# A change to a kernel

A Trainium2 kernel in Tile for eight cores. Each change is traced through the code before it is run; then its result is given, and at the end why.

## The inputs

From the reference program:

~~~python
kernel_name = 'mk_seq_preln_d2_jaxref_r8_9adbea'
~~~

The reference program's inputs, by name, type and shape, before any split over the cores:

~~~text
L0_attn_x: bfloat16 [8, 256, 128]
L0_attn_w_qkv: bfloat16 [384, 128]
L0_attn_w_out: bfloat16 [128, 128]
L0_ffn_w_gate_w: bfloat16 [128, 8]
L0_ffn_w_gate_b: bfloat16 [8]
L0_ffn_W1: bfloat16 [8, 128, 32]
L0_ffn_b1: bfloat16 [8, 32]
L0_ffn_W2: bfloat16 [8, 32, 128]
L0_ffn_b2: bfloat16 [8, 128]
L1_attn_w_kv_down: bfloat16 [128, 128]
L1_attn_w_kv_up: bfloat16 [128, 2048]
L1_attn_w_q: bfloat16 [128, 1024]
L1_attn_w_out: bfloat16 [1024, 128]
L1_ffn_w_in: bfloat16 [512, 128]
L1_ffn_w_out: bfloat16 [128, 256]
L1_ffn_w1: bfloat16 [512, 128]
L1_ffn_w2: bfloat16 [8, 128, 256]
L1_ffn_wg: bfloat16 [2, 128]
L1_ffn_we: bfloat16 [8, 128]
L1_ffn_gb: bfloat16 [2]
L1_ffn_eb: bfloat16 [8]
~~~

## The kernel

This version passes the check below.

~~~python
import ml_dtypes
import numpy as np
import concourse.bass as bass
import concourse.tile as tile
from concourse import bass_isa, mybir
F32 = mybir.dt.float32
BF16 = mybir.dt.bfloat16
I32 = mybir.dt.int32
ALU = mybir.AluOpType
ACT = mybir.ActivationFunctionType
AX = mybir.AxisListType
GROUPS = [list(range(8))]
NEG = -30000.0
def input_shard_spec():
    return {"L0_attn_x": (("core_a", "core_b", "hbm"), None, None)}
def _consts():
    p = np.arange(128)
    ident = np.eye(128)
    keep = (p[:, None] <= p[None, :]).astype(np.float64)
    neg = np.where(p[:, None] <= p[None, :], 0.0, -1e30)
    s = np.arange(256)
    w = np.where(s[:, None] > s[None, :], 1.0, 0.0) + np.where(s[:, None] == s[None, :], -512.0, 0.0)
    w0, w1 = w[0::2], w[1::2]
    bd = np.zeros((128, 16, 9))
    for h in range(16):
        bd[h * 8 : h * 8 + 8, h, :] = 1.0
    jm = np.zeros((128, 4))
    jm[p, (p // 8) % 4] = 1.0
    negkq = np.where(p[:, None] <= p[None, :], 0.0, NEG)
    parts = [ident, np.eye(128) - 1.0 / 128, jm, bd.reshape(128, 144), keep, neg, w0, w1, negkq]
    names = ["ident", "cen", "jm", "bd", "keep", "neg", "w0", "w1", "negkq"]
    offs, o = {}, 0
    for n, a in zip(names, parts):
        offs[n] = (o, a.shape[1])
        o += a.shape[1]
    return np.concatenate(parts, 1).astype(ml_dtypes.bfloat16), offs
def bc(ap, axis, n):
    a = ap.unsqueeze(axis)
    shape = list(a.shape)
    shape[axis] = n
    return a.broadcast_to(shape)
def kernel(tc: tile.TileContext, ins: dict, outs: list) -> None:
    nc = tc.nc
    out = outs[0]
    cdata, offs = _consts()
    V, S, P, T = nc.vector, nc.scalar, nc.gpsimd, nc.tensor
    with (
        tc.sbuf_pool(name="cst", bufs=1) as cst,
        tc.sbuf_pool(name="act", bufs=1) as sb,
        tc.sbuf_pool(name="work", bufs=2) as wk,
        tc.psum_pool(name="ps", bufs=6) as psp,
        tc.psum_pool(name="pt", bufs=2) as ptp,
    ):
        def ps(shape, name, dtype=F32):
            return psp.tile(shape, dtype, name=name, tag="ps")
        def pst(shape, name, dtype=F32):
            return ptp.tile(shape, dtype, name=name, tag="pt")
        def mm(o, l, r, start=True, stop=True):
            return T.matmul(o, l, r, start=start, stop=stop, skip_group_check=True)
        def load(eng, name, shape, src):
            t = cst.tile(shape, BF16, name=name)
            eng.dma_start(out=t[:], in_=src)
            return t
        blk = lambda a: a.rearrange("(i p) d -> p i d", p=128)
        xb = load(nc.sync, "xb", [128, 2, 128], ins["L0_attn_x"][0, :, :].rearrange("(p i) d -> p i d", i=2))
        cc_dram = nc.inline_tensor(cdata, name="kconsts")
        cb = cst.tile([128, cdata.shape[1]], BF16, name="cb")
        c1 = offs["keep"][0]
        nc.scalar.dma_start(out=cb[:, 0:c1], in_=cc_dram[:, 0:c1])
        wqkv = load(nc.sync, "wqkv", [128, 3, 128], blk(ins["L0_attn_w_qkv"][:, :]))
        nc.scalar.dma_start(out=cb[:, c1:], in_=cc_dram[:, c1:])
        wo0 = load(nc.sync, "wo0", [128, 128], ins["L0_attn_w_out"][:, :])
        wdn = load(nc.sync, "wdn", [128, 128], ins["L1_attn_w_kv_down"][:, :])
        wq = load(nc.sync, "wq", [128, 1024], ins["L1_attn_w_q"][:, :])
        wup = load(nc.sync, "wup", [128, 2048], ins["L1_attn_w_kv_up"][:, :])
        wg0 = load(nc.gpsimd, "wg0", [128, 8], ins["L0_ffn_w_gate_w"][:, :])
        gb0 = load(nc.gpsimd, "gb0", [128, 8], ins["L0_ffn_w_gate_b"][:].unsqueeze(0).broadcast_to([128, 8]))
        w1e = load(nc.gpsimd, "w1e", [128, 8, 32], ins["L0_ffn_W1"][:, :, :].rearrange("e d h -> d e h"))
        w2e = load(nc.gpsimd, "w2e", [128, 2, 128], blk(ins["L0_ffn_W2"][:, :, :].flatten_outer_dims()))
        b1b = load(nc.gpsimd, "b1b", [128, 2], ins["L0_ffn_b1"][:, :].flatten().rearrange("(j p) -> p j", p=128))
        b2e = load(nc.gpsimd, "b2e", [8, 128], ins["L0_ffn_b2"][:, :])
        wo1 = load(nc.sync, "wo1", [128, 8, 128], blk(ins["L1_attn_w_out"][:, :]))
        win = cst.tile([128, 8, 128], BF16, name="win")
        nc.sync.dma_start(out=win[:, 0:4], in_=blk(ins["L1_ffn_w_in"][:, :]))
        nc.sync.dma_start(out=win[:, 4:8], in_=blk(ins["L1_ffn_w1"][:, :]))
        wof = load(nc.sync, "wof", [128, 256], ins["L1_ffn_w_out"][:, :])
        w2f = load(nc.sync, "w2f", [128, 8, 256], ins["L1_ffn_w2"][:, :, :].rearrange("e d h -> d e h"))
        wge = cst.tile([10, 128], BF16, name="wge")
        nc.gpsimd.dma_start(out=wge[0:2], in_=ins["L1_ffn_wg"][:, :])
        nc.gpsimd.dma_start(out=wge[2:10], in_=ins["L1_ffn_we"][:, :])
        b10 = cst.tile([128, 10], BF16, name="b10")
        nc.gpsimd.dma_start(out=b10[:, 0:2], in_=ins["L1_ffn_gb"][:].unsqueeze(0).broadcast_to([128, 2]))
        nc.gpsimd.dma_start(out=b10[:, 2:10], in_=ins["L1_ffn_eb"][:].unsqueeze(0).broadcast_to([128, 8]))
        def c(name):
            o, n = offs[name]
            return cb[:, o : o + n]
        ident = c("ident")
        S.preload_act_table_set("natural_log_exp_and_others")
        ENG = {mybir.EngineType.PE, mybir.EngineType.DVE, mybir.EngineType.Activation, mybir.EngineType.Pool}
        eps = cst.tile([128, 1], F32, name="eps")
        V.memset(eps[:], 1e-5)
        ones = cst.tile([128, 1], BF16, name="ones")
        V.memset(ones[:], 1.0)
        ones32 = cst.tile([128, 1], F32, name="ones32")
        V.memset(ones32[:], 1.0)
        ident32 = cst.tile([128, 128], F32, name="ident32")
        jm = cst.tile([128, 4], F32, name="jm")
        def transposes(dst, srcs, eng, nrow=128):
            n = len(srcs)
            pt = pst([128, 8, 128], "ptr", BF16)
            for i, s_ in enumerate(srcs):
                T.transpose(pt[:, i, 0:nrow], s_, ident[0:nrow, 0:nrow])
            if eng is S:
                S.copy(dst, pt[:, 0:n, 0:nrow])
            else:
                eng.tensor_copy(dst, pt[:, 0:n, 0:nrow])
        def ln_tiles(nm):
            return [sb.tile([128, 2, k], F32, name=n + nm) for n, k in (("st", 6), ("mv", 2), ("rs", 1))]
        def ln_stats(xf, tiles):
            st, mv, rs = tiles
            for i in (0, 1):
                V.bn_stats(st[:, i, :], xf[i])
            for i in range(2):
                V.bn_aggr(mv[:, i, :], st[:, i, :])
            S.activation(rs[:], mv[:, :, 1:2], ACT.Ln, bias=eps[:])
            S.activation(rs[:], rs[:], ACT.Exp, scale=-0.5)
        def residual(x, xp, tiles):
            st, mv, rs = tiles
            for i in range(2):
                V.bn_stats(st[:, i, :], xp[i][:])
                S.copy(x[:, 1 - i, :], xp[1 - i][:])
            for i in range(2):
                V.bn_aggr(mv[:, i, :], st[:, i, :])
            S.activation(rs[:], mv[:, :, 1:2], ACT.Ln, bias=eps[:])
            S.activation(rs[:], rs[:], ACT.Exp, scale=-0.5)
        def ln_xn(xf, tiles):
            st, mv, rs = tiles
            xn = wk.tile([128, 2, 128], BF16, name="xn")
            for i in range(2):
                V.tensor_scalar(xn[:, i, :], xf[:, i, :], mv[:, i, 0:1], rs[:, i], ALU.subtract, ALU.mult)
            return xn
        def ln_T(xn, nm, split=True):
            xnT = sb.tile([128, 256], BF16, name="xnT_" + nm)
            xnTv = xnT[:].rearrange("d (p i) -> d i p", i=2)
            pts = [ps([128, 128], "ptx", BF16) for i in range(2)]
            for i in range(2):
                T.transpose(pts[i][:], xn[:, i, :], ident)
            for i in range(2):
                if i == 1 and split:
                    S.copy(xnTv[:, i, :], pts[i][:])
                else:
                    V.tensor_copy(xnTv[:, i, :], pts[i][:])
            return xnT
        def raw_logits(xf, x32, lp, w32):
            xp = ps([128, 2, 128], "xTp")
            for i in range(2):
                T.transpose(xp[:, i, :], xf[:, i, :], ident32[:])
            S.copy(x32[:], xp[:])
            for i in range(2):
                mm(lp[:, i, :], x32[:, i, :], w32, i == 0)
        P.tensor_copy(ident32[:], ident)
        b1f = cst.tile([128, 2], F32, name="b1f")
        va = sb.tile([128, 2, 16, 65], BF16, name="va")
        P.memset(va[:, :, :, 64:65], 1.0)
        v1 = sb.tile([128, 2, 16, 9], BF16, name="v1")
        P.memset(v1[:, :, :, 8:9], 1.0)
        wqkvT = cst.tile([128, 3, 128], BF16, name="wqkvT")
        wdo = cst.tile([128, 2, 128], BF16, name="wdo")
        wdT, wo0T = wdo[:, 0], wdo[:, 1]
        wqT = cst.tile([128, 8, 128], BF16, name="wqT")
        wdkT = cst.tile([128, 8, 128], BF16, name="wdkT")
        am = cst.tile([128, 8, 2, 128], BF16, name="am")
        wdv = cst.tile([128, 2, 512], BF16, name="wdv")
        wgc = cst.tile([128, 8], F32, name="wgc")
        with tc.manual_schedule(engines=ENG):
            V.tensor_copy(jm[:], c("jm"))
            wq_pt = pst([128, 3, 128], "ptr3", BF16)
            for i in range(3):
                T.transpose(wq_pt[:, i, :], wqkv[:, i, :], ident)
            lna = ln_tiles("a0")
            ln_stats([xb[:, 0, :], xb[:, 1, :]], lna)
            V.tensor_copy(wqkvT[:], wq_pt[:, 0:3, :])
            xn = ln_xn(xb, lna)
            xnT = ln_T(xn, "a0")
            qk_ps = ps([128, 2, 256], "qkps")
            for j in (1, 0):
                mm(qk_ps[:, j, :], wqkvT[:, j, :], xnT[:])
            kv_ps = ps([128, 2, 2, 128], "kvps")
            for i in range(2):
                mm(kv_ps[:, i], xnT[:, i * 128 : i * 128 + 128], wqkvT[:, 1:3, :])
            phiT = sb.tile([128, 2, 256], BF16, name="phiT")
            qx = sb.tile([128, 4, 256], BF16, name="qx")
            eqk = sb.tile([128, 2, 256], BF16, name="eqk")
            rq = sb.tile([128, 256], F32, name="rq")
            phik = sb.tile([128, 128], BF16, name="phik")
            ekk = sb.tile([128, 128], BF16, name="ekk")
            S.activation(eqk[:, 1, :], qk_ps[:, 1, :], ACT.Exp)
            S.activation(rq[:], qk_ps[:, 0, :], ACT.Relu, scale=-1.0)
            S.activation(eqk[:, 0, :], rq[:], ACT.Exp, scale=-1.0)
            S.activation(rq[:, 0:128], kv_ps[:, 0, 0, :], ACT.Relu, scale=-1.0)
            S.activation(ekk[:], rq[:, 0:128], ACT.Exp, scale=-1.0)
            V.tensor_scalar(eqk[:, 1, :], eqk[:, 1, :], 1.0, None, ALU.min)
            for j in (1, 0):
                V.scalar_tensor_tensor(phiT[:, j, :], qk_ps[:, j, :], 0.0, eqk[:, j, :], ALU.max, ALU.add)
            pt_wd = pst([128, 2, 128], "ptw", BF16)
            T.transpose(pt_wd[:, 0, :], wdn[:], ident)
            T.transpose(pt_wd[:, 1, :], wo0[:], ident)
            pt_wq = pst([128, 8, 128], "ptq", BF16)
            for j in range(8):
                T.transpose(pt_wq[:, j, :], wq[:, 128 * j : 128 * j + 128], ident)
            for j in range(4):
                if j == 3:
                    S.activation(qx[:, j, :], phiT[:, 0, :], ACT.Copy, scale=jm[:, j : j + 1])
                else:
                    V.tensor_scalar(qx[:, j, :], phiT[:, 0, :], jm[:, j : j + 1], None, ALU.mult)
            S.copy(v1[:, :, :, 0:8], kv_ps[:, :, 1, :].rearrange("p i (h e) -> p i h e", e=8))
            S.copy(wdo[:], pt_wd[:])
            V.scalar_tensor_tensor(phik[:], kv_ps[:, 0, 0, :], 0.0, ekk[:], ALU.max, ALU.add)
            V.tensor_copy(wqT[:], pt_wq[:])
            at0 = sb.tile([128, 2, 16, 128], BF16, name="at0")
            keep = c("keep")
            def wdk(j):
                wp = pst([128, 4, 128], "wdkps")
                for u in range(4):
                    mm(wp[:, u, :], wup[:, 128 * (4 * j + u) : 128 * (4 * j + u) + 128], wdT)
                return wp
            def score(i, g):
                sp = ps([128, 4, 128], "scps")
                r = slice(32 * g, 32 * g + 32)
                mm(sp[:], phiT[r, 1, i * 128 : i * 128 + 128], qx[r, :, i * 128 : i * 128 + 128])
                return sp
            def masked(i, g, sp, how):
                dst = at0[:, i, 4 * g : 4 * g + 4, :]
                if how == "V":
                    V.tensor_tensor(dst, sp[:], bc(keep, 1, 4), ALU.mult)
                elif how == "M":
                    mm(sp[:], ident, bc(c("neg"), 1, 4), False, True)
                    S.activation(dst, sp[:], ACT.Relu)
                else:
                    S.copy(dst, sp[:])
                    P.affine_select(dst, dst, pattern=[[0, 4], [1, 128]], compare_op=ALU.is_ge, fill=0.0, base=0, channel_multiplier=-1)
            u0 = [score(0, g) for g in range(4)]
            u11, u13 = score(1, 1), score(1, 3)
            masked(0, 0, u0[0], "V")
            masked(0, 1, u0[1], "P")
            masked(0, 2, u0[2], "V")
            masked(0, 3, u0[3], "P")
            wpk = [wdk(0)]
            u10, u12 = score(1, 0), score(1, 2)
            masked(1, 1, u11, "P")
            masked(1, 3, u13, "P")
            masked(1, 0, u10, "V")
            masked(1, 2, u12, "V")
            P.tensor_copy(b1f[:], b1b[:])
            wpk.append(wdk(1))
            for j in range(2):
                S.copy(wdkT[:, 4 * j : 4 * j + 4, :], wpk[j][:])
            s_ps = ps([128, 144], "sps")
            mm(s_ps[:], phik[:], v1[:, 0].rearrange("p h e -> p (h e)"))
            sbd = sb.tile([128, 144], BF16, name="sbd")
            V.tensor_tensor(sbd[:], s_ps[:], c("bd"), ALU.mult)
            oT = sb.tile([128, 256], BF16, name="oT")
            den = sb.tile([128, 2, 16], F32, name="den")
            o0 = sb.tile([128, 2, 16, 8], BF16, name="o0")
            def numer(i):
                nps = ps([128, 16, 9], "nps")
                for k, g in enumerate((0, 1, 2, 3) if i == 0 else (1, 3, 0, 2)):
                    for h in range(4 * g, 4 * g + 4):
                        mm(nps[:, h, :], at0[:, i, h, :], v1[:, i, h, :], k == 0 and h == 4 * g, i == 0)
                if i == 1:
                    mm(nps[:].rearrange("p h e -> p (h e)"), phiT[:, 0, 128:256], sbd[:], False, True)
                return nps
            def norm(i, nps):
                V.tensor_scalar(den[:, i], nps[:, :, 8], 1e-6, None, ALU.max)
                V.reciprocal(den[:, i], den[:, i])
                V.tensor_tensor(o0[:, i], nps[:, :, 0:8], bc(den[:, i], 2, 8), ALU.mult)
                pt = ps([128, 128], "pto", BF16)
                T.transpose(pt[:], o0[:, i].rearrange("p h e -> p (h e)"), ident)
                return pt
            def amul(par, j, eng):
                wp = pst([128, 4, 128], "amps")
                b = 64 * par
                for u in range(4):
                    mm(wp[:, u, :], wqT[b : b + 64, 4 * j + u, :], wdkT[b : b + 64, 4 * j + u, :])
                dst = am[:, 4 * j : 4 * j + 4, par, :]
                if eng is S:
                    S.activation(dst, wp[:], ACT.Copy, scale=0.125)
                else:
                    V.tensor_scalar(dst, wp[:], 0.125, None, ALU.mult)
            def dvmul(j, eng):
                wp = pst([128, 512], "wdvps")
                mm(wp[:], wdT, wup[:, 1024 + 512 * j : 1536 + 512 * j])
                if eng is S:
                    S.copy(wdv[:, j, :], wp[:])
                else:
                    V.tensor_copy(wdv[:, j, :], wp[:])
            n0 = numer(0)
            n1 = numer(1)
            amul(0, 0, S)
            amul(1, 0, S)
            amul(0, 1, S)
            amul(1, 1, S)
            gp = ps([128, 8], "gp")
            mm(gp[:], c("cen"), wg0[:])
            S.copy(wgc[:], gp[:])
            pt0 = norm(0, n0)
            pt1 = norm(1, n1)
            V.tensor_copy(oT[:, 0:128], pt0[:])
            V.tensor_copy(oT[:, 128:256], pt1[:])
            x1p = [ps([128, 128], "op0") for i in range(2)]
            for i in range(2):
                mm(x1p[i][:], ident, xb[:, i, :], True, False)
            for i in range(2):
                mm(x1p[i][:], oT[:, i::2], wo0T, False, True)
            x1 = sb.tile([128, 2, 128], F32, name="x1")
            lnb = ln_tiles("f0")
            residual(x1, x1p, lnb)
            x32 = sb.tile([128, 2, 128], F32, name="x32_f0")
            lp = ps([128, 2, 8], "lgp")
            raw_logits(x1, x32, lp, wgc[:])
            S.preload_act_table_set("gelu_and_others")
            lg = sb.tile([128, 2, 8], F32, name="lg")
            top = sb.tile([128, 2, 8], F32, name="top")
            un = sb.tile([128, 2, 8], BF16, name="un")
            xn = ln_xn(x1, lnb)
            rs = lnb[2]
            for i in range(2):
                V.scalar_tensor_tensor(lg[:, i, :], lp[:, i, :], rs[:, i], gb0[:], ALU.mult, ALU.add)
            xnT = ln_T(xn, "f0", False)
            for i in range(2):
                V.max(top[:, i, :], lg[:, i, :])
                V.tensor_scalar(un[:, i, :], lg[:, i, :], top[:, i, 1:2], None, ALU.is_lt)
            h_ps = ps([128, 2, 256], "hps")
            hg = sb.tile([128, 2, 256], BF16, name="hg")
            for j in range(2):
                mm(h_ps[:, j, :], w1e[:, 4 * j : 4 * j + 4, :].rearrange("p e h -> p (e h)"), xnT[:])
            for j in range(2):
                S.activation(hg[:, j, :], h_ps[:, j, :], ACT.Gelu, bias=b1f[:, j : j + 1])
            unx = sb.tile([128, 2, 8, 32], BF16, name="unx")
            hm = sb.tile([128, 2, 256], BF16, name="hm")
            sel8 = sb.tile([8, 256], BF16, name="sel8")
            flag = sb.tile([1, 1], I32, name="flag")
            mn = sb.tile([1, 1], F32, name="mn")
            x2p = [ps([128, 128], "f0ps") for i in range(2)]
            x2 = sb.tile([128, 2, 128], F32, name="x2")
            lnc = ln_tiles("a1")
            def experts(check):
                P.tensor_copy(unx[:, 0], bc(un[:, 0], 2, 32))
                V.tensor_copy(unx[:, 1], bc(un[:, 1], 2, 32))
                vv = ps([128, 2, 256], "vv")
                for i in range(2):
                    for j in range(2):
                        mm(vv[:, j, :], unx[:, i, 4 * j : 4 * j + 4, :].rearrange("p e h -> p (e h)"), c("w%d" % i), j == 0 and i == 0, i == 1)
                v8 = ps([8, 256], "v8")
                for i in range(2):
                    mm(v8[:], un[:, i, :], c("w%d" % i), i == 0, i == 1)
                if check:
                    cnt_ps = ps([1, 8], "cntps")
                    for i in range(2):
                        mm(cnt_ps[:], ones[:], un[:, i, :], i == 0, i == 1)
                V.scalar_tensor_tensor(hm[:, 0, :], vv[:, 0, :], -384.0, hg[:, 0, :], ALU.is_ge, ALU.mult)
                V.tensor_scalar(sel8[:], v8[:], -384.0, None, ALU.is_ge)
                V.scalar_tensor_tensor(hm[:, 1, :], vv[:, 1, :], -384.0, hg[:, 1, :], ALU.is_ge, ALU.mult)
                if check:
                    V.tensor_reduce(mn[:], cnt_ps[:], AX.X, ALU.min)
                    V.tensor_scalar(flag[:], mn[:], 128.0, None, ALU.is_lt)
                rv = None
                if check:
                    dvmul(0, S)
                    dvmul(1, S)
                    S.preload_act_table_set("natural_log_exp_and_others")
                    rv = nc.values_load(flag[0:1, 0:1], min_val=0, max_val=1)
                for i in range(2):
                    mm(x2p[i][:], ident32[:], x1[:, i, :], True, False)
                for i in range(2):
                    mm(x2p[i][:], hm[:, 0, i::2], w2e[:, 0, :], False, False)
                for i in range(2):
                    mm(x2p[i][:], sel8[:, i::2], b2e[:], False, False)
                for i in range(2):
                    mm(x2p[i][:], hm[:, 1, i::2], w2e[:, 1, :], False, True)
                residual(x2, x2p, lnc)
                return rv
            rv = experts(True)
            lga = sb.tile([128, 8, 16], F32, name="lga")
            with tc.collective(replica_groups=GROUPS, shared_outs=[lga[:]], sems=1) as cc:
                (recv,) = cc.sems
                inc = cc.remote_dma_broadcast_einops(lga[:], lg[:].rearrange("p a b -> p (a b)"), remote_sem=recv, repeat="R p f -> S p R f")
                cc.wait_inc(recv, inc, acquire=[lga[:]])
            def gates(dst, src, n, nm):
                tp = sb.tile([128, n, 8], F32, name="gtp" + nm)
                z = sb.tile([128, n, 8], F32, name="gz" + nm)
                sm = sb.tile([128, n], F32, name="gs" + nm)
                for k in range(n):
                    V.max(tp[:, k, :], src[:, k, :])
                V.tensor_tensor(z[:], src, tp[:, :, 0:1].broadcast_to([128, n, 8]), ALU.subtract)
                S.activation(z[:], z[:], ACT.Exp)
                V.tensor_reduce(sm[:], z[:], AX.X, ALU.add)
                V.reciprocal(sm[:], sm[:])
                V.tensor_tensor(z[:], z[:], bc(sm[:], 2, 8), ALU.mult)
                V.tensor_tensor(dst, src, tp[:, :, 1:2].broadcast_to([128, n, 8]), ALU.is_ge)
                V.tensor_tensor(dst, dst, z[:], ALU.mult)
            with tc.If(rv > 0):
                gm = sb.tile([128, 16, 8], F32, name="gm")
                gates(gm[:], lga[:].rearrange("p r (i e) -> p (r i) e", e=8), 16, "a")
                own = sb.tile([128, 2, 8], F32, name="own")
                gates(own[:], lg[:], 2, "o")
                dsum = sb.tile([128, 16], F32, name="dsum")
                V.tensor_reduce(dsum[:], gm[:].rearrange("p (r i) e -> p (i e) r", i=2), AX.X, ALU.add)
                V.tensor_scalar(dsum[:], dsum[:], 1e-6, None, ALU.add)
                V.reciprocal(dsum[:], dsum[:])
                route = sb.tile([128, 16], F32, name="route")
                V.scalar_tensor_tensor(route[:], own[:].rearrange("p i e -> p (i e)"), 8.0, dsum[:], ALU.mult, ALU.mult)
                rt_ps = ps([16, 128], "rtps")
                T.transpose(rt_ps[:], route[:], ident32[:])
                rT = sb.tile([16, 128], F32, name="rT")
                V.tensor_copy(rT[:], rt_ps[:])
                cmp = sb.tile([128, 2, 128], BF16, name="cmp")
                rank = sb.tile([128, 2, 8], F32, name="rank")
                for e_ in range(8):
                    rb = ps([128, 2, 128], "rb")
                    for i in range(2):
                        hot = ident32[0:16, 8 * i + e_ : 8 * i + e_ + 1].broadcast_to([16, 128])
                        mm(rb[:, i, :], hot, rT[:], i == 0, True)
                    for i in range(2):
                        V.tensor_scalar(cmp[:], rb[:], route[:, 8 * i + e_ : 8 * i + e_ + 1], None, ALU.is_gt, ALU.add, accum_out=rank[:, i, e_ : e_ + 1])
                V.scalar_tensor_tensor(un[:], rank[:], 127.5, un[:], ALU.is_gt, ALU.max)
                experts(False)
            xn = ln_xn(x2, lnc)
            xnT = ln_T(xn, "a1")
        winT = cst.tile([128, 8, 128], BF16, name="winT")
        wofT = cst.tile([128, 2, 128], BF16, name="wofT")
        w2T = cst.tile([128, 2, 8, 128], BF16, name="w2T")
        wgeT = cst.tile([128, 10], BF16, name="wgeT")
        wgec = cst.tile([128, 10], F32, name="wgec")
        def ffn_weights(k):
            if k == 0:
                transposes(winT[:], [win[:, j, :] for j in range(8)], V)
                transposes(wgeT[:].unsqueeze(1), [wge[:]], V, nrow=10)
                gp = pst([128, 10], "gp1")
                mm(gp[:], c("cen"), wgeT[:])
                V.tensor_copy(wgec[:], gp[:])
            elif k < 3:
                transposes(w2T[:, k - 1], [w2f[:, e_, 128 * k - 128 : 128 * k] for e_ in range(8)], V)
            else:
                transposes(wofT[:], [wof[:, 128 * j : 128 * j + 128] for j in range(2)], V)
        gT = sb.tile([128, 16, 256], BF16, name="gT")
        e0 = sb.tile([128, 16, 256], BF16, name="e0")
        e1 = sb.tile([128, 16, 128], BF16, name="e1")
        gmm = []
        def gproj(h2, eng):
            gp_ = ps([128, 2, 256], "gps")
            for u in range(2):
                last = mm(gp_[:, u, :], am[:, h2, u, :], xnT[:])
            gmm.append(last.ins)
            if eng is S:
                S.copy(gT[:, 2 * h2 : 2 * h2 + 2, :], gp_[:])
            else:
                V.tensor_copy(gT[:, 2 * h2 : 2 * h2 + 2, :], gp_[:])
        def causal(a):
            P.affine_select(a, a, pattern=[[0, a.shape[1]], [1, 128]], compare_op=ALU.is_ge, fill=0.0, base=0, channel_multiplier=-1)
        def sc0(h2):
            p0 = ps([128, 2, 256], "t0")
            mm(p0[:], xnT[:, 0:128], gT[:, 2 * h2 : 2 * h2 + 2, :])
            S.activation(e0[:, 2 * h2 : 2 * h2 + 2, :], p0[:], ACT.Exp)
            causal(e0[:, 2 * h2 : 2 * h2 + 2, 0:128])
        def sc1(h4):
            p1 = ps([128, 4, 128], "t1")
            mm(p1[:], xnT[:, 128:256], gT[:, 4 * h4 : 4 * h4 + 4, 128:256])
            S.activation(e1[:, 4 * h4 : 4 * h4 + 4, :], p1[:], ACT.Exp)
            causal(e1[:, 4 * h4 : 4 * h4 + 4, :])
        def vproj(i, u):
            pv = ps([128, 8, 64], "pv")
            mm(pv[:].rearrange("p h d -> p (h d)"), xnT[:, 128 * i : 128 * i + 128], wdv[:, u, :])
            S.copy(va[:, i, 8 * u : 8 * u + 8, 0:64], pv[:])
        yb = sb.tile([128, 2, 16, 64], BF16, name="yb")
        yT = sb.tile([128, 8, 256], BF16, name="yT")
        rden = sb.tile([128, 2, 16], F32, name="rden")
        def pv_(i, h4):
            yp = ps([128, 4, 65], "yp")
            for u in range(4):
                h = 4 * h4 + u
                mm(yp[:, u, :], e0[:, h, 128 * i : 128 * i + 128], va[:, 0, h, :], u == 0, i == 0)
                if i == 1:
                    mm(yp[:, u, :], e1[:, h, :], va[:, 1, h, :], False, True)
            V.reciprocal(rden[:, i, 4 * h4 : 4 * h4 + 4], yp[:, :, 64])
            V.tensor_tensor(yb[:, i, 4 * h4 : 4 * h4 + 4, :], yp[:, :, 0:64], bc(rden[:, i, 4 * h4 : 4 * h4 + 4], 2, 64), ALU.mult)
        def ytrans(i, w, eng):
            pt = pst([128, 4, 128], "pty", BF16)
            for j in range(4):
                T.transpose(pt[:, j, :], yb[:, i, 8 * w + 2 * j : 8 * w + 2 * j + 2, :].rearrange("p h d -> p (h d)"), ident)
            dst = yT[:, 4 * w : 4 * w + 4, 128 * i : 128 * i + 128]
            if eng is S:
                S.copy(dst, pt[:])
            else:
                V.tensor_copy(dst, pt[:])
        x3p = [None, None]
        def outproj1(first=False):
            for i in range(2):
                if first:
                    x3p[i] = ps([128, 128], "op1")
                mm(x3p[i][:], ident32[:], x2[:, i, :], True, False)
            for j in range(4):
                for i in range(2):
                    mm(x3p[i][:], yT[:, j, i::2], wo1[:, j, :], False, False)
        gproj(0, V)
        gproj(1, S)
        vproj(0, 0)
        for h4 in range(4):
            sc0(2 * h4)
            if h4 < 3:
                gproj(2 * h4 + 2, V)
                gproj(2 * h4 + 3, S if h4 == 0 else V)
            sc0(2 * h4 + 1)
            sc1(h4)
            with tc.issue_after(gmm[min(2 * h4 + 2, 7)]):
                ffn_weights(h4)
            if h4 == 0:
                vproj(1, 0)
            if h4 == 1:
                vproj(0, 1)
                vproj(1, 1)
            if h4:
                pv_(0, h4 - 1)
                pv_(1, h4 - 1)
            if h4 == 2:
                ytrans(0, 0, V)
                ytrans(1, 0, V)
        outproj1(True)
        pv_(0, 3)
        ytrans(0, 1, S)
        pv_(1, 3)
        ytrans(1, 1, V)
        okd = sb.tile([128, 2, 16], F32, name="okd")
        oks = sb.tile([128, 1], F32, name="oks")
        V.tensor_scalar(okd[:], rden[:], 1e20, None, ALU.is_lt)
        V.scalar_tensor_tensor(okd[:], rden[:], 1e-30, okd[:], ALU.is_gt, ALU.mult)
        V.tensor_reduce(oks[:], okd[:].rearrange("p i h -> p (i h)"), AX.X, ALU.add)
        ok_ps = ps([1, 1], "okps")
        mm(ok_ps[:], oks[:], ones32[:])
        flag2 = sb.tile([1, 1], I32, name="flag2")
        V.tensor_scalar(flag2[:], ok_ps[:], 4095.5, None, ALU.is_lt)
        x3 = sb.tile([128, 2, 128], F32, name="x3")
        x32f = sb.tile([128, 2, 128], F32, name="x32_f1")
        lp = ps([128, 2, 10], "lgp")
        lnf = ln_tiles("f1")
        def outproj2():
            for j in range(4, 8):
                for i in range(2):
                    mm(x3p[i][:], yT[:, j, i::2], wo1[:, j, :], False, j == 7)
            residual(x3, x3p, lnf)
            raw_logits(x3, x32f, lp, wgec[:])
        with tc.manual_schedule(engines=ENG):
            outproj2()
            rv2 = nc.values_load(flag2[0:1, 0:1], min_val=0, max_val=1)
            with tc.If(rv2 > 0):
                s0 = sb.tile([128, 16, 256], F32, name="s0")
                s1 = sb.tile([128, 16, 128], F32, name="s1")
                m0 = sb.tile([128, 16, 256], F32, name="m0")
                m1 = sb.tile([128, 16, 128], F32, name="m1")
                for h2 in range(8):
                    p0 = ps([128, 2, 256], "r0")
                    mm(p0[:], xnT[:, 0:128], gT[:, 2 * h2 : 2 * h2 + 2, :], True, False)
                    mm(p0[:, :, 0:128], ident, bc(c("negkq"), 1, 2), False, True)
                    S.copy(s0[:, 2 * h2 : 2 * h2 + 2, :], p0[:])
                for h4 in range(4):
                    p1 = ps([128, 4, 128], "r1")
                    mm(p1[:], xnT[:, 128:256], gT[:, 4 * h4 : 4 * h4 + 4, 128:256], True, False)
                    mm(p1[:], ident, bc(c("negkq"), 1, 4), False, True)
                    V.tensor_copy(s1[:, 4 * h4 : 4 * h4 + 4, :], p1[:])
                flat = lambda t: t[:].rearrange("p a b -> p (a b)")
                P.partition_all_reduce(flat(m0), flat(s0), 128, bass_isa.ReduceOp.max)
                P.partition_all_reduce(flat(m1), flat(s1), 128, bass_isa.ReduceOp.max)
                V.tensor_tensor(m0[:, :, 128:256], m0[:, :, 128:256], m1[:], ALU.max)
                V.tensor_tensor(s0[:], s0[:], m0[:], ALU.subtract)
                V.tensor_tensor(s1[:], s1[:], m0[:, :, 128:256], ALU.subtract)
                S.activation(e0[:], s0[:], ACT.Exp)
                S.activation(e1[:], s1[:], ACT.Exp)
                for i in range(2):
                    for h4 in range(4):
                        pv_(i, h4)
                    for w in range(2):
                        ytrans(i, w, V)
                outproj1()
                outproj2()
            S.preload_act_table_set("silu_and_others")
            xn = ln_xn(x3, lnf)
            rs = lnf[2]
            rl = sb.tile([128, 2, 10], F32, name="rl")
            for i in range(2):
                V.scalar_tensor_tensor(rl[:, i, :], lp[:, i, :], rs[:, i], b10[:], ALU.mult, ALU.add)
            dg = sb.tile([128, 2, 1], F32, name="dg")
            V.tensor_tensor(dg[:], rl[:, :, 1:2], rl[:, :, 0:1], ALU.subtract)
            xnT = ln_T(xn, "f1", False)
            off = sb.tile([128, 2, 2], F32, name="off")
            V.tensor_scalar(off[:, :, 0:1], dg[:], 0.0, NEG, ALU.is_gt, ALU.mult)
            V.tensor_scalar(off[:, :, 1:2], dg[:], 0.0, NEG, ALU.is_le, ALU.mult)
            z9 = sb.tile([128, 2, 9], F32, name="z9")
            V.scalar_tensor_tensor(z9[:, :, 8], dg[:, :, 0], -1.0, dg[:, :, 0], ALU.mult, ALU.min)
            le = sb.tile([128, 2, 2, 4], F32, name="le")
            V.tensor_tensor(le[:], rl[:, :, 2:10].rearrange("p i (g k) -> p i g k", g=2), bc(off[:], 3, 4), ALU.add)
            lv = le[:].rearrange("p i g k -> p i (g k)")
            tp = sb.tile([128, 2, 8], F32, name="tp")
            for i in range(2):
                V.max(tp[:, i, :], lv[:, i, :])
            V.tensor_tensor(z9[:, :, 0:8], lv, tp[:, :, 0:1].broadcast_to([128, 2, 8]), ALU.subtract)
            wse = sb.tile([128, 2, 8], F32, name="wse")
            V.tensor_tensor(wse[:], lv, tp[:, :, 1:2].broadcast_to([128, 2, 8]), ALU.is_ge)
            hh = sb.tile([128, 2, 2, 256], BF16, name="hh")
            ha, hb, sa = [None, None], [None, None], [None, None]
            for w in (1, 0):
                ha[w] = ps([128, 2, 256], "ha")
                hb[w] = ps([128, 2, 256], "hb")
                sa[w] = sb.tile([128, 2, 256], BF16, name="sa%d" % w)
                for u in range(2):
                    mm(ha[w][:, u, :], winT[:, 4 * w + u, :], xnT[:])
                for u in range(2):
                    mm(hb[w][:, u, :], winT[:, 4 * w + 2 + u, :], xnT[:])
            S.activation(sa[1][:], ha[1][:], ACT.Silu)
            V.tensor_tensor(hh[:, 1], hb[1][:], sa[1][:], ALU.mult)
            th = sb.tile([128, 2, 9], F32, name="th")
            S.activation(th[:], z9[:], ACT.Tanh, scale=0.5)
            S.activation(sa[0][:], ha[0][:], ACT.Silu)
            dn = sb.tile([128, 2, 9], F32, name="dn")
            V.tensor_scalar(dn[:], th[:], -1.0, 1.0, ALU.mult, ALU.add)
            V.reciprocal(dn[:], dn[:])
            ew = sb.tile([128, 2, 9], F32, name="ew")
            V.scalar_tensor_tensor(ew[:], th[:], 1.0, dn[:], ALU.add, ALU.mult)
            es = sb.tile([128, 2], F32, name="es")
            V.tensor_reduce(es[:], ew[:, :, 0:8], AX.X, ALU.add)
            V.tensor_tensor(wse[:], wse[:], ew[:, :, 0:8], ALU.mult)
            V.scalar_tensor_tensor(es[:], ew[:, :, 8], 1.0, es[:], ALU.add, ALU.mult)
            V.reciprocal(es[:], es[:])
            V.tensor_tensor(wse[:], wse[:], bc(es[:], 2, 8), ALU.mult)
            xo = sb.tile([128, 2, 128], BF16, name="xo")
            prod = sb.tile([128, 2, 8, 128], BF16, name="prod")
            fp = ps([128, 2, 128], "f1ps")
            for i in range(2):
                mm(fp[:, i, :], ident32[:], x3[:, i, :], i == 0, False)
            yps = {}
            for i in range(2):
                for u in range(2):
                    yps[i, u] = ps([128, 4, 128], "yps")
                    for j in range(2):
                        mm(yps[i, u][:], hh[:, 1, j, i::2], w2T[:, j, 4 * u : 4 * u + 4, :], j == 0, j == 1)
            for i in range(2):
                V.tensor_tensor(prod[:, i, 0:4, :], yps[i, 0][:], bc(wse[:, i, 0:4], 2, 128), ALU.mult)
                for e_ in range(4):
                    S.activation(prod[:, i, 4 + e_, :], yps[i, 1][:, e_, :], ACT.Copy, scale=wse[:, i, 4 + e_ : 5 + e_])
                if i == 0:
                    V.tensor_tensor(hh[:, 0], hb[0][:], sa[0][:], ALU.mult)
            for i in range(2):
                for e_ in range(8):
                    mm(fp[:, i, :], ident, prod[:, i, e_, :], False, False)
                for j in range(2):
                    mm(fp[:, i, :], hh[:, 0, j, i::2], wofT[:, j, :], False, j == 1)
            S.copy(xo[:, 0, :], fp[:, 0, :])
            V.tensor_copy(xo[:, 1, :], fp[:, 1, :])
        every = sb.tile([128, 8, 256], BF16, name="every")
        with tc.collective(replica_groups=GROUPS, shared_outs=[every[:]], sems=1) as cc:
            (recv,) = cc.sems
            inc = cc.remote_dma_broadcast_einops(every[:], xo[:].rearrange("p a b -> p (a b)"), remote_sem=recv, repeat="R p f -> S p R f")
            cc.wait_inc(recv, inc, acquire=[every[:]])
        nc.sync.dma_start(out=out[:, :, :].rearrange("b (p i) d -> p b (i d)", i=2), in_=every[:])
~~~

## The check

Each version is built for the chip and then run in the instruction-level simulator with its race detector on. The run must end, and the outputs must be finite and agree with the reference within bounds. A version can fail by a data race, a semaphore race, a deadlock, NaN or inf, wrong values, a read of memory that it has not written, or a refusal by the build. The simulator fills memory that was never written with NaN and refuses most reads of bytes that still belong to an earlier tile. Tile gives a tile its slot at its first write; tiles of one tag take their slots in the order in which the code first writes them, while other ready work may be reordered; a deadlock over slots is found when the kernel is built. The race detector takes semaphore waits and drains, with what follows from them, as order. Queue order serves between TensorE's matmuls and transposes, except in the row-tile case below; on another engine it does not order a compute instruction's write after an earlier compute instruction's read, whatever the distance. It also counts as data races, when nothing orders them, two engines on one PSUM bank and 32-partition quadrant, reads included; two matmuls from different row tiles of one tiling mode into one bank and quadrant; and two Pool instructions in which different Q7 cores both read or both write the same 16 partitions, the cores being counted from each operand's start partition. A wait on an engine's compute instruction covers its earlier compute instructions. Most reads of SBUF or PSUM bytes last written under another tensor's name are refused, padding included.

## Change 1, to the kernel above

~~~diff
--- before.py
+++ after.py
@@ -48,11 +48,14 @@
         tc.sbuf_pool(name="cst", bufs=1) as cst,
         tc.sbuf_pool(name="act", bufs=1) as sb,
         tc.sbuf_pool(name="work", bufs=2) as wk,
-        tc.psum_pool(name="ps", bufs=6) as psp,
+        tc.psum_pool(name="ps", bufs=5) as psp,
+        tc.psum_pool(name="px", bufs=1) as pxp,
         tc.psum_pool(name="pt", bufs=2) as ptp,
     ):
         def ps(shape, name, dtype=F32):
             return psp.tile(shape, dtype, name=name, tag="ps")
+        def psx(shape, name, dtype=F32):
+            return pxp.tile(shape, dtype, name=name, tag="px")
         def pst(shape, name, dtype=F32):
             return ptp.tile(shape, dtype, name=name, tag="pt")
         def mm(o, l, r, start=True, stop=True):
@@ -61,6 +64,12 @@
             t = cst.tile(shape, BF16, name=name)
             eng.dma_start(out=t[:], in_=src)
             return t
+        wz = cst.tile([128, 256], BF16, name="wz")
+        V.memset(wz[:], 1.0)
+        wps = []
+        def warm(n):
+            for _ in range(n):
+                mm(wps[-1][:], wz[:, 0:128], wz[:])
         blk = lambda a: a.rearrange("(i p) d -> p i d", p=128)
         xb = load(nc.sync, "xb", [128, 2, 128], ins["L0_attn_x"][0, :, :].rearrange("(p i) d -> p i d", i=2))
         cc_dram = nc.inline_tensor(cdata, name="kconsts")
@@ -101,6 +110,8 @@
         V.memset(eps[:], 1e-5)
         ones = cst.tile([128, 1], BF16, name="ones")
         V.memset(ones[:], 1.0)
+        thr = cst.tile([128, 1], F32, name="thr")
+        V.memset(thr[:], 384.5)
         ones32 = cst.tile([128, 1], F32, name="ones32")
         V.memset(ones32[:], 1.0)
         ident32 = cst.tile([128, 128], F32, name="ident32")
@@ -151,11 +162,12 @@
                 else:
                     V.tensor_copy(xnTv[:, i, :], pts[i][:])
             return xnT
-        def raw_logits(xf, x32, lp, w32):
+        def raw_logits(xf, x32, lp, w32, W):
             xp = ps([128, 2, 128], "xTp")
             for i in range(2):
                 T.transpose(xp[:, i, :], xf[:, i, :], ident32[:])
             S.copy(x32[:], xp[:])
+            warm(W)
             for i in range(2):
                 mm(lp[:, i, :], x32[:, i, :], w32, i == 0)
         P.tensor_copy(ident32[:], ident)
@@ -170,18 +182,28 @@
         wqT = cst.tile([128, 8, 128], BF16, name="wqT")
         wdkT = cst.tile([128, 8, 128], BF16, name="wdkT")
         am = cst.tile([128, 8, 2, 128], BF16, name="am")
+        winT = cst.tile([128, 8, 128], BF16, name="winT")
+        wofT = cst.tile([128, 2, 128], BF16, name="wofT")
+        w2T = cst.tile([128, 2, 8, 128], BF16, name="w2T")
+        wgeT = cst.tile([128, 10], BF16, name="wgeT")
+        wgec = cst.tile([128, 10], F32, name="wgec")
+        wp_w2 = []
         wdv = cst.tile([128, 2, 512], BF16, name="wdv")
         wgc = cst.tile([128, 8], F32, name="wgc")
         with tc.manual_schedule(engines=ENG):
             V.tensor_copy(jm[:], c("jm"))
+            wps.append(psx([128, 256], "warm"))
+            warm(13)
             wq_pt = pst([128, 3, 128], "ptr3", BF16)
             for i in range(3):
                 T.transpose(wq_pt[:, i, :], wqkv[:, i, :], ident)
+            warm(3)
             lna = ln_tiles("a0")
             ln_stats([xb[:, 0, :], xb[:, 1, :]], lna)
             V.tensor_copy(wqkvT[:], wq_pt[:, 0:3, :])
             xn = ln_xn(xb, lna)
             xnT = ln_T(xn, "a0")
+            warm(3)
             qk_ps = ps([128, 2, 256], "qkps")
             for j in (1, 0):
                 mm(qk_ps[:, j, :], wqkvT[:, j, :], xnT[:])
@@ -239,6 +261,7 @@
                 else:
                     S.copy(dst, sp[:])
                     P.affine_select(dst, dst, pattern=[[0, 4], [1, 128]], compare_op=ALU.is_ge, fill=0.0, base=0, channel_multiplier=-1)
+            warm(5)
             u0 = [score(0, g) for g in range(4)]
             u11, u13 = score(1, 1), score(1, 3)
             masked(0, 0, u0[0], "V")
@@ -246,6 +269,7 @@
             masked(0, 2, u0[2], "V")
             masked(0, 3, u0[3], "P")
             wpk = [wdk(0)]
+            warm(4)
             u10, u12 = score(1, 0), score(1, 2)
             masked(1, 1, u11, "P")
             masked(1, 3, u13, "P")
@@ -255,6 +279,7 @@
             wpk.append(wdk(1))
             for j in range(2):
                 S.copy(wdkT[:, 4 * j : 4 * j + 4, :], wpk[j][:])
+            warm(4)
             s_ps = ps([128, 144], "sps")
             mm(s_ps[:], phik[:], v1[:, 0].rearrange("p h e -> p (h e)"))
             sbd = sb.tile([128, 144], BF16, name="sbd")
@@ -295,41 +320,58 @@
                 else:
                     V.tensor_copy(wdv[:, j, :], wp[:])
             n0 = numer(0)
-            n1 = numer(1)
             amul(0, 0, S)
             amul(1, 0, S)
-            amul(0, 1, S)
-            amul(1, 1, S)
+            n1 = numer(1)
             gp = ps([128, 8], "gp")
             mm(gp[:], c("cen"), wg0[:])
             S.copy(wgc[:], gp[:])
+            warm(3)
             pt0 = norm(0, n0)
+            amul(0, 1, S)
+            amul(1, 1, S)
+            warm(3)
             pt1 = norm(1, n1)
             V.tensor_copy(oT[:, 0:128], pt0[:])
             V.tensor_copy(oT[:, 128:256], pt1[:])
             x1p = [ps([128, 128], "op0") for i in range(2)]
             for i in range(2):
                 mm(x1p[i][:], ident, xb[:, i, :], True, False)
+            warm(3)
             for i in range(2):
                 mm(x1p[i][:], oT[:, i::2], wo0T, False, True)
+            wp_win = pst([128, 8, 128], "ptwin", BF16)
+            for j in range(8):
+                T.transpose(wp_win[:, j, :], win[:, j, :], ident)
             x1 = sb.tile([128, 2, 128], F32, name="x1")
             lnb = ln_tiles("f0")
             residual(x1, x1p, lnb)
             x32 = sb.tile([128, 2, 128], F32, name="x32_f0")
             lp = ps([128, 2, 8], "lgp")
-            raw_logits(x1, x32, lp, wgc[:])
+            warm(2)
+            xTp = ps([128, 2, 128], "xTp")
+            for i in range(2):
+                T.transpose(xTp[:, i, :], x1[:, i, :], ident32[:])
+            S.copy(x32[:], xTp[:])
             S.preload_act_table_set("gelu_and_others")
+            x2p = [ps([128, 128], "f0ps") for i in range(2)]
+            for i in range(2):
+                mm(x2p[i][:], ident32[:], x1[:, i, :], True, False)
+            V.tensor_copy(winT[:], wp_win[:])
+            xn = ln_xn(x1, lnb)
+            for i in range(2):
+                mm(lp[:, i, :], x32[:, i, :], wgc[:], i == 0)
+            rs = lnb[2]
             lg = sb.tile([128, 2, 8], F32, name="lg")
             top = sb.tile([128, 2, 8], F32, name="top")
             un = sb.tile([128, 2, 8], BF16, name="un")
-            xn = ln_xn(x1, lnb)
-            rs = lnb[2]
             for i in range(2):
                 V.scalar_tensor_tensor(lg[:, i, :], lp[:, i, :], rs[:, i], gb0[:], ALU.mult, ALU.add)
             xnT = ln_T(xn, "f0", False)
             for i in range(2):
                 V.max(top[:, i, :], lg[:, i, :])
                 V.tensor_scalar(un[:, i, :], lg[:, i, :], top[:, i, 1:2], None, ALU.is_lt)
+            warm(2)
             h_ps = ps([128, 2, 256], "hps")
             hg = sb.tile([128, 2, 256], BF16, name="hg")
             for j in range(2):
@@ -341,44 +383,54 @@
             sel8 = sb.tile([8, 256], BF16, name="sel8")
             flag = sb.tile([1, 1], I32, name="flag")
             mn = sb.tile([1, 1], F32, name="mn")
-            x2p = [ps([128, 128], "f0ps") for i in range(2)]
             x2 = sb.tile([128, 2, 128], F32, name="x2")
             lnc = ln_tiles("a1")
             def experts(check):
                 P.tensor_copy(unx[:, 0], bc(un[:, 0], 2, 32))
                 V.tensor_copy(unx[:, 1], bc(un[:, 1], 2, 32))
+                if check:
+                    warm(3)
                 vv = ps([128, 2, 256], "vv")
                 for i in range(2):
                     for j in range(2):
                         mm(vv[:, j, :], unx[:, i, 4 * j : 4 * j + 4, :].rearrange("p e h -> p (e h)"), c("w%d" % i), j == 0 and i == 0, i == 1)
-                v8 = ps([8, 256], "v8")
-                for i in range(2):
-                    mm(v8[:], un[:, i, :], c("w%d" % i), i == 0, i == 1)
                 if check:
                     cnt_ps = ps([1, 8], "cntps")
                     for i in range(2):
                         mm(cnt_ps[:], ones[:], un[:, i, :], i == 0, i == 1)
-                V.scalar_tensor_tensor(hm[:, 0, :], vv[:, 0, :], -384.0, hg[:, 0, :], ALU.is_ge, ALU.mult)
-                V.tensor_scalar(sel8[:], v8[:], -384.0, None, ALU.is_ge)
-                V.scalar_tensor_tensor(hm[:, 1, :], vv[:, 1, :], -384.0, hg[:, 1, :], ALU.is_ge, ALU.mult)
+                v8 = ps([8, 256], "v8")
+                for i in range(2):
+                    mm(v8[:], un[:, i, :], c("w%d" % i), i == 0, i == 1)
+                S.activation(sel8[:], v8[:], ACT.Sign, bias=thr[0:8])
+                S.activation(sel8[:], sel8[:], ACT.Relu)
                 if check:
                     V.tensor_reduce(mn[:], cnt_ps[:], AX.X, ALU.min)
+                for j in range(2):
+                    V.scalar_tensor_tensor(hm[:, j, :], vv[:, j, :], -384.0, hg[:, j, :], ALU.is_ge, ALU.mult)
+                if check:
                     V.tensor_scalar(flag[:], mn[:], 128.0, None, ALU.is_lt)
-                rv = None
-                if check:
                     dvmul(0, S)
                     dvmul(1, S)
                     S.preload_act_table_set("natural_log_exp_and_others")
-                    rv = nc.values_load(flag[0:1, 0:1], min_val=0, max_val=1)
-                for i in range(2):
-                    mm(x2p[i][:], ident32[:], x1[:, i, :], True, False)
+                else:
+                    for i in range(2):
+                        mm(x2p[i][:], ident32[:], x1[:, i, :], True, False)
                 for i in range(2):
                     mm(x2p[i][:], hm[:, 0, i::2], w2e[:, 0, :], False, False)
                 for i in range(2):
                     mm(x2p[i][:], sel8[:, i::2], b2e[:], False, False)
                 for i in range(2):
                     mm(x2p[i][:], hm[:, 1, i::2], w2e[:, 1, :], False, True)
+                rv = None
+                if check:
+                    wp_w2.append(pst([128, 8, 128], "ptw2", BF16))
+                    for e_ in range(8):
+                        T.transpose(wp_w2[0][:, e_, :], w2f[:, e_, 0:128], ident)
+                    rv = nc.values_load(flag[0:1, 0:1], min_val=0, max_val=1)
                 residual(x2, x2p, lnc)
+                if check:
+                    V.tensor_copy(w2T[:, 0], wp_w2[0][:])
+                    warm(6)
                 return rv
             rv = experts(True)
             lga = sb.tile([128, 8, 16], F32, name="lga")
@@ -427,21 +479,15 @@
                 experts(False)
             xn = ln_xn(x2, lnc)
             xnT = ln_T(xn, "a1")
-        winT = cst.tile([128, 8, 128], BF16, name="winT")
-        wofT = cst.tile([128, 2, 128], BF16, name="wofT")
-        w2T = cst.tile([128, 2, 8, 128], BF16, name="w2T")
-        wgeT = cst.tile([128, 10], BF16, name="wgeT")
-        wgec = cst.tile([128, 10], F32, name="wgec")
         def ffn_weights(k):
             if k == 0:
-                transposes(winT[:], [win[:, j, :] for j in range(8)], V)
                 transposes(wgeT[:].unsqueeze(1), [wge[:]], V, nrow=10)
                 gp = pst([128, 10], "gp1")
                 mm(gp[:], c("cen"), wgeT[:])
                 V.tensor_copy(wgec[:], gp[:])
-            elif k < 3:
-                transposes(w2T[:, k - 1], [w2f[:, e_, 128 * k - 128 : 128 * k] for e_ in range(8)], V)
-            else:
+            elif k == 1:
+                transposes(w2T[:, 1], [w2f[:, e_, 128:256] for e_ in range(8)], V)
+            elif k == 2:
                 transposes(wofT[:], [wof[:, 128 * j : 128 * j + 128] for j in range(2)], V)
         gT = sb.tile([128, 16, 256], BF16, name="gT")
         e0 = sb.tile([128, 16, 256], BF16, name="e0")
@@ -475,8 +521,8 @@
         yb = sb.tile([128, 2, 16, 64], BF16, name="yb")
         yT = sb.tile([128, 8, 256], BF16, name="yT")
         rden = sb.tile([128, 2, 16], F32, name="rden")
-        def pv_(i, h4):
-            yp = ps([128, 4, 65], "yp")
+        def pv_(i, h4, alloc=psx):
+            yp = alloc([128, 4, 65], "yp")
             for u in range(4):
                 h = 4 * h4 + u
                 mm(yp[:, u, :], e0[:, h, 128 * i : 128 * i + 128], va[:, 0, h, :], u == 0, i == 0)
@@ -523,8 +569,8 @@
                 pv_(0, h4 - 1)
                 pv_(1, h4 - 1)
             if h4 == 2:
-                ytrans(0, 0, V)
-                ytrans(1, 0, V)
+                ytrans(0, 0, S)
+                ytrans(1, 0, S)
         outproj1(True)
         pv_(0, 3)
         ytrans(0, 1, S)
@@ -543,14 +589,16 @@
         x32f = sb.tile([128, 2, 128], F32, name="x32_f1")
         lp = ps([128, 2, 10], "lgp")
         lnf = ln_tiles("f1")
-        def outproj2():
+        def outproj2(W):
             for j in range(4, 8):
                 for i in range(2):
                     mm(x3p[i][:], yT[:, j, i::2], wo1[:, j, :], False, j == 7)
             residual(x3, x3p, lnf)
-            raw_logits(x3, x32f, lp, wgec[:])
+            warm(2 * W)
+            raw_logits(x3, x32f, lp, wgec[:], W)
         with tc.manual_schedule(engines=ENG):
-            outproj2()
+            wps.append(psx([128, 256], "warm2"))
+            outproj2(3)
             rv2 = nc.values_load(flag2[0:1, 0:1], min_val=0, max_val=1)
             with tc.If(rv2 > 0):
                 s0 = sb.tile([128, 16, 256], F32, name="s0")
@@ -577,12 +625,13 @@
                 S.activation(e1[:], s1[:], ACT.Exp)
                 for i in range(2):
                     for h4 in range(4):
-                        pv_(i, h4)
+                        pv_(i, h4, ps)
                     for w in range(2):
                         ytrans(i, w, V)
                 outproj1()
-                outproj2()
+                outproj2(0)
             S.preload_act_table_set("silu_and_others")
+            warm(4)
             xn = ln_xn(x3, lnf)
             rs = lnf[2]
             rl = sb.tile([128, 2, 10], F32, name="rl")
@@ -605,6 +654,10 @@
             V.tensor_tensor(z9[:, :, 0:8], lv, tp[:, :, 0:1].broadcast_to([128, 2, 8]), ALU.subtract)
             wse = sb.tile([128, 2, 8], F32, name="wse")
             V.tensor_tensor(wse[:], lv, tp[:, :, 1:2].broadcast_to([128, 2, 8]), ALU.is_ge)
+            warm(3)
+            fp = ps([128, 2, 128], "f1ps")
+            for i in range(2):
+                mm(fp[:, i, :], ident32[:], x3[:, i, :], i == 0, False)
             hh = sb.tile([128, 2, 2, 256], BF16, name="hh")
             ha, hb, sa = [None, None], [None, None], [None, None]
             for w in (1, 0):
@@ -633,9 +686,6 @@
             V.tensor_tensor(wse[:], wse[:], bc(es[:], 2, 8), ALU.mult)
             xo = sb.tile([128, 2, 128], BF16, name="xo")
             prod = sb.tile([128, 2, 8, 128], BF16, name="prod")
-            fp = ps([128, 2, 128], "f1ps")
-            for i in range(2):
-                mm(fp[:, i, :], ident32[:], x3[:, i, :], i == 0, False)
             yps = {}
             for i in range(2):
                 for u in range(2):
~~~

### Trace

1. Hunks in the diff's order.
 - Pools: `ps` goes from 6 to 5, new `px` has 1, `pt` keeps 2.
 - New SBUF `wz` and helper `warm(n)`, writing `wps[-1]`.
 - `thr` is added (384.5).
 - `raw_logits` takes W.
 - `winT`, `wofT`, `w2T`, `wgeT`, `wgec` are allocated earlier.
 - `warm` calls are spread over PE code.
 - `amul` and `numer(1)` are reordered.
 - `win` transposes move early (tag `pt`).
 - `x2p` is opened before the logits, with `lp` after it.
 - `experts`: `v8` and `cnt` swap, `sel8` comes from Sign and Relu, `wp_w2` is added, `values_load` moves.
 - `ffn_weights` is renumbered.
 - `pv_` draws from `px`, or from `ps` inside the second If.
 - `ytrans` at h4 == 2 goes to ScalarE.
 - `outproj2(W)` uses tile `warm2`.
 - `fp` is opened before `ha`.

2. Bank total: 5 + 1 + 2 = 8 banks. The largest tiles, [128, 8, 128] bf16, take 2048 bytes, one bank; `warm` at [128, 256] fp32 takes 1024. This fits. SBUF grows by `wz` (512 bytes), `thr` and padding; the moved tiles existed already.

3. Does `warm` read or damage anything? `V.memset(wz[:], 1.0)` writes all of `wz` before any `mm(wps[-1][:], wz[:, 0:128], wz[:])`. `wps.append(psx(...))` precedes `warm(13)`, so the index is valid. Every call has start=True and fills 128x256 of its own bank, value 128, never read. The Trainium skill's PSUM page says that a first matmul clears bits only in the bank it writes, so the open groups in `x1p` and `x2p` keep their bits.

4. `px` with one slot. Tile `warm` is last written by `warm(6)` in `experts(True)`; `experts(False)` issues none. Then `yp` from `pv_` takes the slot eight times. Each `yp` is read by `V.reciprocal` and `V.tensor_tensor`, which depend on no later PE work, so the next `yp` only waits. `warm2` is first written in `outproj2`, after the last `pv_(1, 3)`. It lives through the second If to the later `warm(4)` and `warm(3)`. Would a `pv_` inside that If need `px` and never get it? The line `pv_(i, h4, ps)` draws from `ps`, and `outproj2(0)` warms zero times. This closes.

5. `ps` with 5 slots, score phase. `u0` takes four, `u11` the fifth, and `u13` is a sixth tile before any `masked` line in the code. PE stalls at `u13`. Can a slot free without PE advancing? `masked(0, 0, u0[0], "V")` needs `u0[0]`, already written, and `keep`. Earlier VectorE work, ending at `V.tensor_copy(wqT[:], pt_wq[:])`, needs only earlier PE transposes. So VectorE reads `u0[0]`, the slot frees, and `u13` goes on. `u10` and `u12` come after the readers of `u0`. The schedule names a set of engines and their queues run independently, so no cycle arises.

6. Middle of the kernel. At `numer`, live tiles are `n0`, `n1`, `gp`, then `pt0`, `pt1`; each reader precedes the next need. At the experts, `x2p` holds 2 and `h_ps` is read by Gelu first; `vv`, `cnt_ps`, `v8` bring the count to 5, which exactly fits. In the first If, `x2p` holds 2, `rt_ps` and the `rb` tiles come next, then `vv` and `v8`. No excess.

7. Tail. `fp`, `ha[1]`, `hb[1]`, `ha[0]`, `hb[0]` make 5, the two `ptx` tiles and `lp` having earlier readers. At `yps`, `fp` and `hb[0]` are live, and four `yps` would make 6. The fourth, `yps[1, 1]`, waits for the VectorE product that reads `yps[0, 0]`. That needs `wse`, built from `z9`, Tanh and VectorE work with no later matmul. PE resumes. This closes as in step 5.

8. `pt` with 2 slots. `wp_win` is written after `x1p` and read by `V.tensor_copy(winT[:], wp_win[:])`, which waits only for earlier PE work and DMA. The two `dvmul` tiles are read by ScalarE; `wp_w2` then takes a slot and VectorE copies it after `residual`. The `amul` pair uses row tiles at 0 and 64; each call takes its own tile, and a slot is reused only after its ScalarE or VectorE reader. No row-tile clash shares a bank unordered.

9. Is the weight content the same? `w2T[:, 0]` came from `w2f[:, e_, 0:128]` under k = 1 and does now; k = 1 now fills `w2T[:, 1]` from 128:256; k = 2 fills `wofT` from both halves. k = 0 still fills `wgeT` and `wgec`. k = 3 issues nothing under `issue_after`, which is harmless. All eight `win` blocks reach `winT`. Every byte read later is written.

10. `sel8`: each `v8` entry is an integer, a count from 0 to 255, less 512 where `un` is one. The old test was v8 >= -384. Sign of v8 + 384.5 is Sign(0.5) = 1 at -384 and Sign(-0.5) = -1 at -385; Relu then gives 1 or 0. Zero is never hit. `thr[0:8]` is [8, 1] fp32 on the same partitions, written by memset. The in-place Relu is a tracked dependence within ScalarE. The skill's ScalarE page lists sign among the 1-ULP functions, and states that the back end puts a load before every activation needing one.

11. Reordered accumulations. `x2p` gets `ident32 x x1` with start=True after `residual` has produced `x1`; the three later matmul pairs use start=False. In the If, the `else` arm reopens it with start=True after the first `residual` reads. `lp[:, 0]` starts and `lp[:, 1]` finds cleared bits. `fp` does the same, and reads `x3` after the second If, so a recomputed `x3` is used. Values are unchanged.

12. The flag: `V.tensor_scalar(flag...)` still depends on `mn`, and `values_load` follows it in the code and precedes `tc.If(rv > 0)`. Moving it after the matmuls alters time only. The skipped `x1` opening in `experts(True)` was done earlier, so none is missing or doubled.

13. Weighing: the riskiest points are `u13` and the fourth `yps`, each the sixth tile on five slots; the readers `masked(0, 0, ...)` and the `prod` product for `yps[0, 0]` close them, as neither needs later PE work. The remaining doubt is how strictly the builder orders across engines. A pass is forecast.

Verdict before the run: it passes the check (chance of passing: 82 in 100).

### Result

The version passed the check.

## Why change 1 passed

A near version deadlocked:

~~~text
concourse.bass_interp.DeadlockException: Deadlock detected!
Tile yp_1059 (needed by I-999, BassTileConditionalBlock from kernel.py::603) is waiting for a slot of tag 'px' of pool 'px' (bufs=1); all of that tag's slots are held by warm2_953.
If the tiles on a line above must be live at the same time, raise bufs= for their tag or give some of them another tag.
Core 0, ins I-1187, InstLoadActFuncSet from kernel.py::633 deadlocked waiting for instruction I-999, BassTileConditionalBlock from kernel.py::603 to start in instruction I-1187
[cut]
~~~

From that version to this one:

~~~diff
--- before.py
+++ after.py
@@ -522,6 +522,6 @@
         yT = sb.tile([128, 8, 256], BF16, name="yT")
         rden = sb.tile([128, 2, 16], F32, name="rden")
-        def pv_(i, h4):
-            yp = psx([128, 4, 65], "yp")
+        def pv_(i, h4, alloc=psx):
+            yp = alloc([128, 4, 65], "yp")
             for u in range(4):
                 h = 4 * h4 + u
@@ -626,5 +626,5 @@
                 for i in range(2):
                     for h4 in range(4):
-                        pv_(i, h4)
+                        pv_(i, h4, ps)
                     for w in range(2):
                         ytrans(i, w, V)
~~~

The place where it could most easily have broken is the second If, where `pv_` needs a PSUM slot while `warm2` still holds the only slot of `px`. `wps.append(psx([128, 256], "warm2"))` precedes that If, and `warm(4)` and `warm(3)` after it still write the tile. A release depends on all accessors, so `warm2` is live across the whole block.

The line that keeps it right is `pv_(i, h4, ps)`. Inside the If, `lp` and the two `x3p` tiles hold three of the five `ps` slots. Two remain, and each `yp` frees its slot once `V.reciprocal` and `V.tensor_tensor` have read it.

The near version had `pv_(i, h4)` with `yp = psx(...)`. Its message names the pair: `yp_1059`, needed by I-999, waits for tag `px` (bufs=1), held by `warm2_953`. The block cannot start without the slot, and the slot cannot be freed before warm-up matmuls that follow the block. I-1187, a table load, in turn waits for I-999.

The rule, that a tag's tiles share its bufs slots and a slot stays held until its tile's last access, comes from the code and the message. Found while building, the cycle leaves no program for a chip. The main-path `pv_` calls keep `psx` safely: `warm`'s last write precedes them, and `warm2` comes after the last.

The trace in hindsight. The forecast was right. Step 4 decided it: it asked whether a `pv_` inside the If would need `px`, and closed that with `pv_(i, h4, ps)`, though without counting the `ps` slots there (three held, two free).

Step 5 is false in "needs only earlier PE transposes": that stretch of VectorE work includes the `phik` instruction, which reads `kv_ps`, a matmul output, and `ekk` from ScalarE. None of these needs later PE work, so the conclusion stands.

Step 13 ranked `u13` and the fourth `yps` as riskiest and left out the `px` case that deadlocked the near version. The pass settles the doubt about ordering across engines for this build in the simulator.

To carry over. When a change puts a long-lived PSUM tile in a pool with one buffer, list its first and last accesses, and check whether any block between them, a conditional one above all, first writes another tile of that tag.
